# A change to a kernel

A Trainium2 kernel in raw Bass. Each change is traced through the code before it is run; then its result is given, and at the end why.

## The inputs

From the reference program:

~~~python
kernel_name = 'mk_seq_preln_d4_jaxref_r8_3e2077'
~~~

The reference program's inputs, by name, type and shape:

~~~text
L0_attn_x: float32 [16, 256, 128]
L0_attn_WQ: float32 [128, 128]
L0_attn_WK: float32 [128, 128]
L0_attn_WV: float32 [128, 128]
L0_attn_WO: float32 [128, 128]
L0_ffn_Wr: float32 [128, 8]
L0_ffn_br: float32 [8]
L0_ffn_W1: float32 [8, 128, 512]
L0_ffn_b1: float32 [8, 512]
L0_ffn_W2: float32 [8, 512, 128]
L0_ffn_b2: float32 [8, 128]
L1_attn_Wq: float32 [128, 128]
L1_attn_Wk: float32 [128, 128]
L1_attn_Wv: float32 [128, 128]
L1_attn_Wo: float32 [128, 128]
L1_ffn_g1: float32 [128]
L1_ffn_g2: float32 [128]
L1_ffn_Wq: float32 [128, 128]
L1_ffn_Wkc: float32 [32, 128]
L1_ffn_Wvc: float32 [32, 128]
L1_ffn_Wo: float32 [128, 128]
L1_ffn_Wr: float32 [8, 128]
L1_ffn_expert_bias: float32 [8]
L1_ffn_sW1: float32 [128, 128]
L1_ffn_sW2: float32 [128, 128]
L1_ffn_sW3: float32 [128, 128]
L1_ffn_eW1: float32 [8, 128, 128]
L1_ffn_eW2: float32 [8, 128, 128]
L1_ffn_eW3: float32 [8, 128, 128]
L2_attn_wqkv: float32 [128, 384]
L2_attn_wo: float32 [128, 128]
L2_ffn_n1_w: float32 [128]
L2_ffn_qkv_w: float32 [384, 128]
L2_ffn_o_w: float32 [128, 128]
L2_ffn_n2_w: float32 [128]
L2_ffn_gate_w: float32 [8, 128]
L2_ffn_up_w: float32 [512, 128]
L2_ffn_down_w: float32 [128, 512]
L3_attn_w_qkv: float32 [384, 128]
L3_attn_b_qkv: float32 [384]
L3_attn_w_out: float32 [128, 128]
L3_attn_b_out: float32 [128]
L3_ffn_qweights: int32 [6, 128, 128]
L3_ffn_scales: float32 [6, 128, 8]
L3_ffn_biases: float32 [6, 128]
L3_ffn_lora_a: float32 [6, 32, 128]
L3_ffn_lora_b: float32 [6, 128, 32]
L3_ffn_ln_gamma: float32 [3, 128]
L3_ffn_ln_beta: float32 [3, 128]
~~~

## The kernel

This version passes the check below. Parts that the changes do not touch are left out, as marked.

~~~python
from contextlib import ExitStack
import numpy as np
import concourse.bass as bass
from concourse import mybir
ALU = mybir.AluOpType
ACT = mybir.ActivationFunctionType
F32 = mybir.dt.float32
F32R = mybir.dt.float32r
BF16 = mybir.dt.bfloat16
U32 = mybir.dt.uint32
I32 = mybir.dt.int32
AX = mybir.AxisListType
P = 128
BATCH, SEQ = 16, 256
PAIR = 2
TOK = PAIR * SEQ
TILES = TOK // P
PASSES = BATCH // PAIR
HEADS, HD = 16, 8
GROUPS, QUAD = 4, 32
HPG = HEADS // GROUPS
V1 = HD + 1
V2 = 2 * V1
EXPERTS = 8
# ... lines 25 to 27 left out
MQH, MQD = 4, 32
MV1 = MQD + 1
BANKS = 4
SLOTS = 64
NEG = -1.0e30
RANK, QGROUP = 32, 16
LIN_EPS = 1e-5
CLIP = float(np.float32(1.0) - np.float32(1e-7))
# ... lines 36 to 47 stand in the diff
    "moe0": [("router", EXPERTS), ("rbias", EXPERTS), ("w1", EXPERTS * FF0), ("b1", EXPERTS * CH0),
             ("w2", EXPERTS * FF0), ("b2", P)],
# ... lines 50 to 59 left out
ONCE = ("masks", "lora")
LOADS = {"const": ("const",), "masks": ("masks",), "first": ("causal0",), "moe0": ("moe0",), "front": ("causal1", "mqa", "moe1"),
         "lora": ("lora",), "back": ("qlora", "linear"), "late": ("causal2", "mlp", "arccos")}
def columns():
    out, at = {}, 0
    for stage, parts in STAGES.items():
        first, names = at, {}
# ... lines 67 to 78 left out
    def __init__(self, sem, counts, ahead=0):
        self.sem, self.base, self.total, self.ahead = sem, {}, 0, ahead
# ... lines 81 to 83 left out
    def at(self, turn, stage, n=1):
        return turn.count(self.total, self.ahead + self.base[stage] + n)
# ... lines 86 to 89 left out
CAUSAL = ("causal0", "causal1", "causal2")
HEADED_STAGES = ("causal0", "causal1", "linear", "causal2")
ATTENTION = HEADED_STAGES + ("mqa", "arccos")
NORMS = {
# ... lines 94 to 107 left out
TWICE = ("mqa", "causal2")
# ... lines 109 to 113 left out
ESETS = PAIR * HPG
TRIOS = (3, 3, 2)
CSETS = GROUPS * len(TRIOS)
HEADW = SEQ + P
QSETS = PAIR * 2
WROWS = 2 * EXPERTS
UNITS = PAIR * 2
UHEADS = HEADS // 2
ARC_STEPS = 6
FSETS = EXPERTS * 2
REGION = 62688
# ... lines 125 to 132 left out
def weave(runs, halves):
    if runs:
        for half in halves:
# ... lines 136 to 139 left out
    for half in halves:
        for _ in half:
            pass
# ... lines 143 to 149 stand in the diff
class Region:
    def __init__(self, nc, ctx, name, size):
        self.nc, self.ctx, self.name, self.size = nc, ctx, name, size
        ctx.enter_context(nc.sbuf_tensor(f"{name}_region", [P, size // 4], F32))
        self.base = nc.sbuf_base - size
        self.v18 = ctx.enter_context(nc.sbuf_tensor(f"{name}_v18", [P, TILES, HEADS, V2], F32))
        self.ps = ctx.enter_context(nc.psum_tensor(f"{name}_ps", [P, BANKS, 512], F32))
# ... lines 157 to 162 left out
class Half:
    def __init__(self, region, name, parts, passes):
        nc = region.nc
        stages = {n for _, n in parts} | {"load"}
        self.front, self.region, self.passes = parts is FRONT, region, passes
# ... lines 168 to 176 left out
        def rounded(buf, shape, first=0):
            return nc.alloc_sbuf_tensor_at(f"{name}_{buf}", shape, F32R, offset=region.base + used[1] + 4 * first)
        used = [0, 0]
        def signal(sig, counts, ahead=0):
            mine = {s: n for s, n in counts.items() if s in stages}
            if not mine:
                return None
            slot = ALIKE.get(sig, sig)
            out = Signal(region.sem(slot), mine, region.spent.get(slot, ahead))
            region.spent[slot] = out.ahead + passes * out.total
            return out
        self.ps = region.ps
        self.x = sb("x", [P, TOK])
        self.z = sb("z", [P, TOK])
        self.xn = sb("xn", [P, TOK])
# ... lines 192 to 196 left out
        self.q4r, self.k4r = qkr[:, 0:GROUPS, :], qkr[:, GROUPS:, :]
        self.wbc = self.qk
        self.v18 = region.v18
        self.v9 = self.v18[:, :, :, 0:V1]
        if self.front:
# ... lines 202 to 204 left out
            scratch = sb("scratch", [P, 7 * TOK])
# ... lines 206 to 209 left out
        else:
            self.vs = sb("vs", [P, 2, UHEADS, V1])
            self.nsum = sb("nsum", [P, 2, UHEADS])
            scratch = sb("cosines", [P, 2 * 2 * UHEADS * SEQ])
# ... lines 214 to 221 left out
        self.parts["arccos"] = [] if self.front else [self.y[:], self.z[:], self.sq[:], self.cen[:]]
        self.recip = {s: scratch[:, 0:TOK] for s in HEADED_STAGES}
# ... lines 224 to 230 stand in the diff
            self.back_to_tok = self.qk[:, 4:8, :].rearrange("p a c -> p (a c)")
            self.slot_of = self.split_parts[:, :].rearrange("p (n c) -> p n c", c=SLOTS)
# ... lines 233 to 249 left out
        self.norm_sq = signal("norm_sq", {n: 1 for n in norms})
        self.norm_var = signal("norm_var", {n: 1 for n in norms})
# ... lines 252 to 266 stand in the diff
        self.max_pair = signal("max_pair", {s: 1 for s in CAUSAL + ("mqa",)})
# ... lines 268 to 276 stand in the diff
        self.den_ps = signal("den_ps", {s: 1 for s in HEADED_STAGES + ("arccos",)})
        self.den_ln = signal("den_ln", {s: 1 for s in HEADED_STAGES + ("arccos",)})
        self.rden_ready = signal("rden_ready", {s: 1 for s in HEADED_STAGES + ("arccos",)})
        self.den_step = signal("den_step", {"mqa": 2 * PAIR})
        self.y_ready = signal("y_ready", {"mqa": PAIR})
# ... lines 282 to 289 left out
        self.gap_ready = signal("gap_ready", {"moe1": 1})
        self.gap_exp = signal("gap_exp", {"moe1": 1})
# ... lines 292 to 302 left out
        self.wT_ps = signal("wT_ps", {"moe1": 1})
# ... lines 304 to 313 left out
        self.arc_raw = signal("arc_raw", {"arccos": 2})
        self.arc_sq = signal("arc_sq", {"arccos": 2})
        self.arc_norm_ps = signal("arc_norm_ps", {"arccos": 2})
# ... lines 317 to 330 left out
def build(nc, x_dram, w_dram, qw_dram, out_dram):
    cols, width = columns()
    with ExitStack() as ctx:
        def sb(name, shape, dt=F32):
            return ctx.enter_context(nc.sbuf_tensor(name, shape, dt))
        def sem(name):
            return ctx.enter_context(nc.semaphore(name))
        skip = cols["const"][0]
# ... lines 339 to 345 stand in the diff
        weff_int = nc.alloc_sbuf_tensor_at("weff_int", [P, 6 * P], I32, offset=nc.sbuf_base - 4 * 6 * P)
        ident_bf, mask_q, before_bf = (sb(n, [P, P], BF16) for n in ("ident_bf", "mask_q", "before_bf"))
# ... lines 348 to 351 left out
        handed = [sb(f"handed{i}", [P, TOK]) for i in range(2)]
        one, two = Region(nc, ctx, "one", REGION), Region(nc, ctx, "two", REGION)
# ... lines 354 to 360 stand in the diff
            if stage in ONCE:
                return once_at(stage)[:, at - cols[stage][0]:at - cols[stage][0] + n]
            return wts[:, at - skip:at - skip + n]
        def C(name):
            return W("const", name)
# ... lines 366 to 376 left out
        def weights_of(s):
            return loaded[group[s]], 16 * len(LOADS[group[s]])
# ... lines 379 to 381 left out
        def centre_bank(n):
            return 3 if n in TWICE else 0
        def norm_pe(pe, h, turn, n):
            src, _, centred, _, _, gain = NORMS[n]
# ... lines 386 to 397 left out
        def norm_act(act, h, turn, n):
            src, _, centred, eps, _, _ = NORMS[n]
# ... lines 400 to 425 left out
        def norm_dve(dve, h, turn, n):
            src, dst, centred, _, _, gain = NORMS[n]
# ... lines 428 to 452 left out
        def take_over_dve(dve, h, turn):
# ... lines 454 to 464 left out
            dve.wait_ge(h.resid.sem, h.resid.at(turn, "load"))
            nc.vector.tensor_copy(handed[0][:], handed[1][:]).then_inc(moved, 1)
        def rows(j, n):
            return slice(QUAD * j, QUAD * j + n)
        def values_pe(h, bank, w, n):
            for t in range(TILES):
                last = nc.tensor.matmul(h.ps[:, bank, t * n:(t + 1) * n], h.xn[:, t * P:(t + 1) * P], w,
                                        start=True, stop=True)
            last.then_inc(h.v_ps.sem, 1)
        def headed_project_pe(pe, h, turn, s):
# ... lines 475 to 538 stand in the diff
            return (b, 0, P, 0, GROUPS, js) if part == 0 else (b, 1, SEQ, 2 * (part - 1), 2, js)
        def max_pe(pe, h, turn, s):
            for m in range(MSETS):
                yield
                b, qt, keys, g0, ng, js = mset(m)
                if m == 0:
                    yield
                    pe.wait_ge(h.q_ready.sem, h.q_ready.at(turn, s, 2))
                    pe.wait_ge(h.k_ready.sem, h.k_ready.at(turn, s, 2))
                    pe.wait_ge(h.v_ready.sem, h.v_ready.at(turn, s))
# ... lines 549 to 573 left out
        def max_dve(dve, h, turn, s):
            for m in range(MSETS):
                yield
                b, qt, keys, g0, ng, js = mset(m)
# ... lines 578 to 582 left out
                into = max_columns(h, slice(2 * b + qt, 2 * b + qt + 1), 0)[:, 0, js, g0:g0 + ng]
# ... lines 584 to 595 left out
        def trio(e):
            g, i = e // len(TRIOS), e % len(TRIOS)
            first = sum(TRIOS[:i])
            return g, [(n // HPG, n % HPG) for n in range(first, first + TRIOS[i])]
        def causal_scores_pe(pe, h, turn, s):
            for e in range(CSETS + 1):
                yield
                if e < CSETS:
                    g, heads = trio(e)
# ... lines 605 to 624 left out
                    last.then_inc(h.score_ps.sem, 1)
                if e > 0:
                    yield from causal_pv_pe(pe, h, turn, s, e - 1)
        def causal_pv_pe(pe, h, turn, s, e):
            g, heads = trio(e)
            yield
            pe.wait_ge(h.probs_ready.sem, h.probs_ready.at(turn, s, e + 1))
            if e % len(TRIOS) == 0:
                if g > 0:
                    pe.wait_ge(h.part_ready.sem, h.part_ready.at(turn, s, g))
# ... lines 635 to 638 left out
            for k, (b, j) in enumerate(heads):
                last = nc.tensor.matmul(h.ps[rows(j, V2), 3, b * SEQ + P:(b + 1) * SEQ], h.v18[:, 2 * b + 1, GROUPS * j + g, :],
# ... lines 641 to 699 stand in the diff
                n = TRIOS[e % len(TRIOS)]
                if e % len(TRIOS) == 1 and e > 1:
# ... lines 702 to 704 left out
                act.wait_ge(h.score_ps.sem, h.score_ps.at(turn, s, e + 1))
                if e >= 2:
                    act.wait_ge(h.pv_ps.sem, h.pv_ps.at(turn, s, e - 1))
                nc.scalar.activation(h.probs[:, e % 2, 0:n * HEADW].rearrange("p (k c) -> p k c", c=HEADW),
                                     h.ps[:, 0:n, 0:HEADW], ACT.Exp, scale=float(HD) ** -0.5).then_inc(h.probs_ready.sem, 1)
        def causal_parts_dve(dve, h, turn, s):
# ... lines 711 to 737 stand in the diff
            dve.wait_ge(h.part_high.sem, h.part_high.at(turn, s, j + 1))
            split_dve(dve, h.ps[:, 3, :], h.part_hi, "p_low", h.split_parts[:, j * TOK:(j + 1) * TOK], h.part_ready)
        def headed_part_act(act, h, turn, s, j):
            yield
            act.wait_ge(h.pv_ps.sem, h.pv_ps.at(turn, s, (len(TRIOS) if s in CAUSAL else PAIR) * (j + 1)))
            if j > 0:
                act.wait_ge(h.part_ready.sem, h.part_ready.at(turn, s, j))
            high_act(act, h.ps[:, 3, :], h.part_hi, "p_sign", h.part_high)
# ... lines 746 to 758 stand in the diff
            nc.tensor.matmul(h.ps[:, 1, :], W(s, "o"), h.xn[:], start=True, stop=True).then_inc(h.o_ps.sem, 1)
        def heads_out_act(act, h, turn, s):
# ... lines 761 to 765 left out
            if s == "linear":
                nc.scalar.activation(recip, h.ps[:, 1, :], ACT.Ln, bias=C("lin_eps")).then_inc(h.den_ln.sem, 1)
# ... lines 768 to 796 left out
        def headed_act(act, h, turn, s):
            yield from headed_project_act(act, h, turn, s)
            if s in CAUSAL:
# ... lines 800 to 806 stand in the diff
        def headed_dve(dve, h, turn, s):
# ... lines 808 to 816 left out
        def mqa_norm_dve(dve, h, turn, s, b):
            heads, dims = MQH, MQD
            yield
            dve.wait_ge(h.pv_ps.sem, h.pv_ps.at(turn, s, QSETS // PAIR * (b + 1)))
            o = h.ps[:, 3, 0:2 * heads * (dims + 1)].rearrange("p (h d) -> p h d", d=dims + 1)
            r = h.rden[:, b, :].unsqueeze(2)
            nc.vector.tensor_copy(r, o[:, :, dims:]).then_inc(h.den_step.sem, 1)
# ... lines 824 to 844 left out
        def mqa_pe(pe, h, turn, s):
# ... lines 846 to 872 left out
            for e in range(QSETS + 1):
# ... lines 874 to 891 left out
                if e > 0:
# ... lines 893 to 897 left out
                    for i in range(2):
                        for qt in range(2):
                            c = (qt * MQH + 2 * jp + i) * MV1
                            for kt in range(2):
                                w = (i * 2 + kt) * SEQ + qt * P
                                last = nc.tensor.matmul(h.ps[:, 3, c:c + MV1], h.probs[:, (e - 1) % 2, w:w + P],
                                                        h.v33[:, 2 * b + kt, :], start=(kt == 0), stop=(kt == 1),
                                                        skip_group_check=True)
# ... lines 906 to 955 left out
                nc.tensor.matmul(h.ps[:, bank, :], C("blk8"), square[:], start=True, stop=True).then_inc(h.arc_norm_ps.sem, 1)
# ... lines 957 to 995 left out
        def arccos_pv_pe(pe, h, turn, s, u):
# ... lines 997 to 1007 left out
            last.then_inc(h.pv_ps.sem, 1)
        def arccos_act(act, h, turn, s):
            yield
            for i, (bias, ps_sig, raw, square) in enumerate((("bq", h.q_ps, h.y, h.sq), ("bk", h.k_ps, h.z, h.cen))):
                yield
                act.wait_ge(ps_sig.sem, ps_sig.at(turn, s))
                nc.scalar.activation(raw[:], h.ps[:, i, :], ACT.Identity, bias=W(s, bias)).then_inc(h.arc_raw.sem, 1)
                yield
                act.wait_ge(h.arc_raw.sem, h.arc_raw.at(turn, s, i + 1))
                nc.scalar.activation(square[:], raw[:], ACT.Square).then_inc(h.arc_sq.sem, 1)
            yield
            for i, rn in enumerate((h.sq, h.xn)):
# ... lines 1020 to 1022 left out
                nc.scalar.activation(rn[:], rn[:], ACT.Ln, scale=float(2 ** 20)).then_inc(h.arc_ln.sem, 1)
                yield
# ... lines 1025 to 1031 stand in the diff
                    yield
                    act.wait_ge(h.head_ps.sem, h.head_ps.at(turn, s, 2 * i + c + 1))
# ... lines 1034 to 1036 left out
            for u in range(UNITS):
                cosines = h.cosines[:, u % 2, :]
                for n, (func, scale, bias, in_table) in enumerate(steps):
# ... lines 1040 to 1047 left out
                    else:
                        nc.scalar.activation(cosines, cosines, func, scale=scale, bias=C(bias)).then_inc(h.arc_pass.sem, 1)
# ... lines 1050 to 1500 left out
                pe.wait_ge(h.norm_out.sem, h.norm_out.at(turn, "qlora"))
# ... lines 1502 to 1518 left out
                                 bias=W("qlora", "beta")[:, i:i + 1]).then_inc(h.gelu_ready.sem, 1)
        def block_dve(dve, h, turn, s):
# ... lines 1521 to 1528 left out
            out, done = (h.z, h.resid) if i < 2 else (h.y, h.lin_sum)
# ... lines 1530 to 1536 left out
        def table(name):
# ... lines 1538 to 1540 left out
        def run(eng, runs, stage_of, before_back=None):
            def half(h, parts, turn):
# ... lines 1543 to 1553 left out
        def _(sp):
            def load(s):
                first, end, _ = cols[s]
                into = once_at(s) if s in ONCE else wts[:, first - skip:end - skip]
                sp.dma_start(into, w_dram[:, first:end]).then_inc(loaded[group[s]], 16)
            def load_x(p, tokens):
                if not isinstance(p, Turn):
                    p = Turn(None, p)
                sp.wait_ge(one_front.resid.sem, one_front.resid.at(p, "load"))
# ... lines 1563 to 1572 left out
            for s in ("causal0", "moe0", "causal1", "mqa", "moe1"):
                load(s)
# ... lines 1575 to 1585 stand in the diff
                store(two_back, Turn(i, 0), bass.ds(i * TOK, TOK))
            for p in range(PASSES - 3, PASSES - 1):
# ... lines 1588 to 1591 left out
        def _(pool):
            for h in (one_front, two_front):
                nc.gpsimd.memset(h.v18[:], 1.0).then_inc(consts_ready, 1)
                nc.gpsimd.memset(h.negm[:], 0.0).then_inc(consts_ready, 1)
# ... lines 1596 to 1602 stand in the diff
                last = nc.tensor.matmul(two_back.ps[:, i // 4, i % 4 * P:(i % 4 + 1) * P],
                                        W("lora", "la")[0:RANK, i * P:(i + 1) * P],
# ... lines 1605 to 1611 stand in the diff
            pe.wait_ge(consts_ready, CONSTS)
            run(pe, PE_RUNS, {"norm": norm_pe, "causal": headed_pe, "linear": headed_pe, "mqa": mqa_pe, "moe0": moe0_pe,
                     "moe1": moe1_pe, "mlp": mlp_pe, "arccos": arccos_pe, "block": block_pe}, lora_pe)
        @block.scalar
        def _(act):
            act.wait_ge(loaded["const"], 16)
            act.wait_ge(consts_ready, CONSTS)
            run(act, ACT_RUNS, {"norm": norm_act, "causal": headed_act, "linear": headed_act, "mqa": mqa_act, "moe0": moe0_act,
                      "moe1": moe1_act, "mlp": mlp_act, "arccos": arccos_act, "block": block_act})
        def dequant_dve(dve):
# ... lines 1622 to 1624 left out
            nc.vector.tensor_scalar(weff[:], weff[:], 1.0 / 7.5, -1.0, ALU.mult, ALU.add).then_inc(dequant_step, 1)
            dve.wait_ge(dequant_step, 2)
            dve.wait_ge(loaded["lora"], 16)
            nc.vector.tensor_tensor(weff[:], weff[:], W("lora", "scale"), ALU.mult).then_inc(dequant_step, 1)
# ... lines 1629 to 1633 left out
        def _(dve):
# ... lines 1635 to 1637 left out
            nc.vector.tensor_copy(mask_q[:], W("masks", "mask_q")).then_inc(consts_ready, 1)
            nc.vector.tensor_copy(before_bf[:], W("masks", "before")).then_inc(consts_ready, 1)
            nc.vector.tensor_copy(max_rows[:], C("max_rows")).then_inc(consts_ready, 1)
            nc.vector.tensor_copy(ones_bf[:], W("masks", "ones")[:, 0:1]).then_inc(consts_ready, 1)
            for name in picks:
                nc.vector.tensor_copy(picks[name][:], C(name)).then_inc(consts_ready, 1)
            nc.vector.tensor_copy(expert_rows[:], C("expert_rows")).then_inc(consts_ready, 1)
# ... lines 1645 to 1649 left out
def _constants():
    p = np.arange(P)
    head, dim = p // HD, p % HD
# ... lines 1653 to 1655 left out
    den = np.zeros((P, HPG, P), np.float32)
    for first in (0, V1):
        den[QUAD * (head // HPG) + first + HD, head % HPG, p] = 1.0
# ... lines 1659 to 1664 stand in the diff
    keep = (~later.T).astype(np.float32)
    q_low, k_low, m_low, w_low = p % QUAD // 16, p % 16 // HD, p % 2, p % WROWS // EXPERTS
    p_low = (p % QUAD >= V1).astype(np.float32)
    def col(v):
        return np.broadcast_to(np.asarray(v, np.float32), (P,))[:, None]
    return {"ident": np.eye(P, dtype=np.float32), "blk8": (head[:, None] == head[None, :]).astype(np.float32),
# ... lines 1671 to 1674 left out
            "m_low": col(m_low), "m_sign": col(2 * m_low - 1),
            "p_low": col(p_low), "p_sign": col(2 * p_low - 1),
# ... lines 1677 to 1686 stand in the diff
    return w.transpose(1, 0, 2).reshape(w.shape[1], -1)
def _chunks(w):
    n, h, o = w.shape
    return w.reshape(n, h // P, P, o).transpose(2, 0, 1, 3).reshape(P, -1)
def kernel(**inputs):
# ... lines 1692 to 1699 stand in the diff
    b3 = a["L3_attn_b_qkv"]
    both = {n: np.concatenate([a[f"L1_ffn_e{n}"], a[f"L1_ffn_s{n}"][None]], 0) for n in ("W1", "W2", "W3")}
    parts = {
# ... lines 1703 to 1707 left out
        "causal1": headed(a["L1_attn_Wq"].T, a["L1_attn_Wk"].T, a["L1_attn_Wv"].T, a["L1_attn_Wo"].T),
        "mqa": {"g": a["L1_ffn_g1"][:, None], "q": a["L1_ffn_Wq"].T, "k": np.tile(a["L1_ffn_Wkc"].T, (1, MQH)),
# ... lines 1710 to 1716 stand in the diff
                "down": _chunks(a["L2_ffn_down_w"].T[None])},
        "arccos": {"q": qkv3[:, 0:P], "k": qkv3[:, P:2 * P], "v": qkv3[:, 2 * P:], "o": a["L3_attn_w_out"].T,
# ... lines 1719 to 1734 left out
~~~

## The check

Each version is built for the chip and then run in the instruction-level simulator with its race detector on. The run must end, and the outputs must be finite and agree with the reference within bounds. A version can fail by a data race, a semaphore race, a deadlock, NaN or inf, wrong values, a read of memory that it has not written, or a refusal by the build. The simulator fills memory that was never written with NaN and refuses most reads of bytes that still belong to an earlier tile.

## Change 1, to the kernel above

~~~diff
--- before.py
+++ after.py
@@ -36,12 +36,13 @@
 CLIP_LO = float(np.float32(-1.0) + np.float32(1e-7))
 GEO_POWER = -3.2
 LN_EXP = "natural_log_exp_and_others"
-HEADED = [("q", GROUPS * P), ("k", GROUPS * P), ("v", P), ("o", P)]
+HEADED = [("q", P), ("k", P), ("v", P), ("o", P)]
+SPLITS = ("q_of_high", "q_of_low", "k_of_high", "k_of_low")
 STAGES = {
     "masks": [("mask_q", P), ("before", P), ("ones", P)],
     "lora": [("scale", 6 * P), ("la", 6 * P), ("lb", 6 * P)],
     "const": [("ident", P), ("blk8", P), ("esel", GROUPS * P), ("keep_k", P), ("mean", P), ("centre", P),
-              ("den", HPG * P), ("dense", HPG * P),
+              ("den", HPG * P), ("dense", HPG * P), *((n, GROUPS * P) for n in SPLITS),
               ("max_rows", GROUPS), ("q_low", 1), ("q_sign", 1), ("k_low", 1), ("k_sign", 1), ("m_low", 1), ("m_sign", 1), ("w_low", 1), ("w_sign", 1), ("p_low", 1), ("p_sign", 1), ("expert_rows", EXPERTS),
               ("iota", SLOTS + 1), ("eps5", 1), ("eps6", 1), ("eps56", 1), ("half", 1), ("one", 1), ("ln1024", 1), ("lin_eps", 1)],
     "causal0": HEADED,
@@ -143,7 +144,7 @@
 def in_turn(parts, turn, stage_of):
     for kind, name in parts:
         yield from stage_of[kind](turn, name)
-ALIKE = {"rect_ready": "den_step", "full_ready": "y_ready", "arc_raw": "gap_ready", "arc_sq": "gap_exp", "arc_norm_ps": "wT_ps",
+ALIKE = {"rect_ready": "den_step", "token_keys": "y_ready", "arc_raw": "gap_ready", "arc_sq": "gap_exp", "arc_norm_ps": "wT_ps",
          "arc_floor": "chosen_ready", "arc_ln": "wT_high", "arc_rn": "wT_ready", "arc_unit": "place_ps", "cos_ready": "gate_ready",
          "head_ps": "xT_ps", "nsum_step": "xT_high", "vs_ready": "xT_ready", "lin_ps": "disp_ready", "gelu_ready": "xd_ps",
          "lin_sum": "xd_ready", "negm_clear": "hid_rest", "arc_pass": "dispw_ready"}
@@ -224,7 +225,9 @@
         self.recip["arccos"] = self.q4[:, 0, :]
         self.probs = scratch[:, 0:6 * TOK].rearrange("p (s c) -> p s c", s=2)
         self.high = scratch[:, 0:GROUPS * TOK].rearrange("p (g t) -> p g t", g=GROUPS)
-        self.rect = scratch[:, GROUPS * TOK:2 * GROUPS * TOK].rearrange("p (g t) -> p g t", g=GROUPS) if not self.front else None
+        if not self.front:
+            state = scratch[:, 14 * TOK:16 * TOK].rearrange("p (n b c) -> p n b c", n=4, b=PAIR)
+            self.rect, self.keys_tok, self.state_y, self.state_d = (state[:, n] for n in range(4))
         if self.front:
             self.tok_high, self.tok_low = qkr[:, 0, :], qkr[:, 1, :]
             self.slot_out = self.qk[:, 2:4, :].rearrange("p a c -> p (a c)")
@@ -252,15 +255,15 @@
         self.norm_ln = signal("norm_ln", {n: 2 if n in TWICE else 1 for n in norms})
         self.norm_rstd = signal("norm_rstd", {n: 2 if n in TWICE else 1 for n in norms})
         self.norm_out = signal("norm_out", {n: 2 if n in TWICE else 1 for n in norms})
-        self.q_ps = signal("q_ps", {s: 2 for s in HEADED_STAGES} | {"mqa": 1, "arccos": 1})
-        self.k_ps = signal("k_ps", {s: 2 for s in HEADED_STAGES} | {"mqa": 1, "arccos": 1})
-        self.v_ps = signal("v_ps", {s: 1 for s in ATTENTION})
-        self.q_high = signal("q_high", {s: 2 for s in HEADED_STAGES + ("arccos",)})
-        self.k_high = signal("k_high", {s: 2 for s in HEADED_STAGES + ("arccos",)})
-        self.rect_ready = signal("rect_ready", {"linear": 4})
+        self.q_ps = signal("q_ps", {s: 3 for s in HEADED_STAGES} | {"mqa": 1, "arccos": 1})
+        self.k_ps = signal("k_ps", {s: 4 if s == "linear" else 3 for s in HEADED_STAGES} | {"mqa": 1, "arccos": 1})
+        self.v_ps = signal("v_ps", {s: 2 if s == "linear" else 1 for s in ATTENTION})
+        self.q_split = signal("q_split", {s: 2 for s in HEADED_STAGES + ("arccos",)})
+        self.k_split = signal("k_split", {s: 2 for s in HEADED_STAGES + ("arccos",)})
+        self.rect_ready = signal("rect_ready", {"linear": 1})
         self.q_ready = signal("q_ready", {s: 2 for s in HEADED_STAGES + ("arccos",)} | {"mqa": 1})
         self.k_ready = signal("k_ready", {s: 2 for s in HEADED_STAGES + ("arccos",)} | {"mqa": 1})
-        self.v_ready = signal("v_ready", {s: 1 for s in ATTENTION})
+        self.v_ready = signal("v_ready", {s: 2 if s == "linear" else 1 for s in ATTENTION})
         self.max_ps = signal("max_ps", {s: MSETS for s in CAUSAL} | {"mqa": 2 * TILES})
         self.max_done = signal("max_done", {s: MSETS for s in CAUSAL} | {"mqa": 2 * TILES})
         self.negm_clear = signal("negm_clear", {"causal2": 1})
@@ -268,9 +271,9 @@
         self.negm_high = signal("negm_high", {s: 1 for s in CAUSAL + ("mqa",)})
         self.negm_ps = signal("negm_ps", {s: 1 for s in CAUSAL + ("mqa",)})
         self.negm_ready = signal("negm_ready", {s: 1 for s in CAUSAL + ("mqa",)})
-        self.score_ps = signal("score_ps", {s: CSETS for s in CAUSAL} | {"linear": 2 * ESETS, "mqa": QSETS, "arccos": 2 * UNITS})
+        self.score_ps = signal("score_ps", {s: CSETS for s in CAUSAL} | {"linear": ESETS, "mqa": QSETS, "arccos": 2 * UNITS})
         self.probs_ready = signal("probs_ready", {s: CSETS for s in CAUSAL} | {"linear": ESETS, "mqa": QSETS})
-        self.full_ready = signal("full_ready", {"linear": ESETS})
+        self.token_keys = signal("token_keys", {"linear": 1})
         self.pv_ps = signal("pv_ps", {s: CSETS for s in CAUSAL} | {"linear": ESETS, "mqa": QSETS, "arccos": UNITS})
         self.part_high = signal("part_high", {s: HPG for s in HEADED_STAGES})
         self.part_ready = signal("part_ready", {s: HPG for s in HEADED_STAGES} | {"arccos": UNITS})
@@ -339,7 +342,7 @@
         wts = sb("wts", [P, width - skip])
         wts_base = nc.sbuf_base - 4 * (width - skip)
         picks = {}
-        for n in ("den", "dense"):
+        for n in ("den", "dense") + SPLITS:
             first = cols["const"][2][n][0] - skip
             picks[n] = nc.alloc_sbuf_tensor_at(f"picks_{n}", [P, HPG * P], F32R, offset=wts_base + 4 * first)
         weff = sb("weff", [P, 6 * P])
@@ -354,7 +357,7 @@
         one_front, two_front = Half(one, "front", FRONT, PASSES - 1), Half(two, "front2", FRONT, 1)
         two_back, one_back = Half(two, "back", BACK, PASSES - 1), Half(one, "back2", BACK, 1)
         def once_at(s):
-            first = cols["arccos" if s == "masks" else "causal2"][0] - skip
+            first = cols["linear"][0] - skip + (cols["lora"][1] - cols["lora"][0] if s == "masks" else 0)
             return wts[:, first:first + cols[s][1] - cols[s][0]]
         def W(stage, name):
             at, n = cols[stage][2][name]
@@ -475,64 +478,90 @@
             yield
             pe.wait_ge(*weights_of(s))
             pe.wait_ge(h.norm_out.sem, h.norm_out.at(turn, s))
+            nc.tensor.matmul(h.ps[:, 0, :], W(s, "q"), h.xn[:], start=True, stop=True).then_inc(h.q_ps.sem, 1)
+            nc.tensor.matmul(h.ps[:, 1, :], W(s, "k"), h.xn[:], start=True, stop=True).then_inc(h.k_ps.sem, 1)
+            values_pe(h, 2, W(s, "v"), P)
+            if s == "linear":
+                for b in range(PAIR):
+                    last = nc.tensor.matmul(h.ps[:, 3, b * P:(b + 1) * P], h.xn[:, 2 * b * P:(2 * b + 1) * P], W(s, "k"),
+                                            start=True, stop=True)
+                last.then_inc(h.k_ps.sem, 1)
+            yield
+            pe.wait_ge(h.q_split.sem, h.q_split.at(turn, s, 2))
+            pe.wait_ge(h.k_split.sem, h.k_split.at(turn, s, 2))
+            pe.wait_ge(h.v_ready.sem, h.v_ready.at(turn, s))
+            if s == "linear":
+                pe.wait_ge(h.token_keys.sem, h.token_keys.at(turn, s))
+                pe.wait_ge(h.rect_ready.sem, h.rect_ready.at(turn, s))
+            if s in TWICE:
+                pe.wait_ge(h.norm_out.sem, h.norm_out.at(turn, s, 2))
+            spread_pe(h, 0, ("q_of_high", "q_of_low"), h.q_ps)
+            yield
+            pe.wait_ge(h.q_ready.sem, h.q_ready.at(turn, s, 2))
+            spread_pe(h, 2, ("k_of_high", "k_of_low"), h.k_ps)
+        def spread_pe(h, first, tables, done):
             for g in range(GROUPS):
-                if g == centre_bank(s) and s in TWICE:
-                    pe.wait_ge(h.norm_out.sem, h.norm_out.at(turn, s, 2))
-                last = nc.tensor.matmul(h.ps[:, g, :], W(s, "q")[:, g * P:(g + 1) * P], h.xn[:], start=True, stop=True)
+                for i, table in enumerate(tables):
+                    last = nc.tensor.matmul(h.ps[:, g, :], picks[table][:, g * P:(g + 1) * P], halves_of(h, first + i),
+                                            start=(i == 0), stop=(i == 1))
                 if g % 2:
-                    last.then_inc(h.q_ps.sem, 1)
-            yield
-            for g in range(GROUPS):
-                if g % 2 == 0:
-                    yield
-                    pe.wait_ge(h.q_ready.sem, h.q_ready.at(turn, s, g // 2 + 1))
-                last = nc.tensor.matmul(h.ps[:, g, :], W(s, "k")[:, g * P:(g + 1) * P], h.xn[:], start=True, stop=True)
-                if g % 2:
-                    last.then_inc(h.k_ps.sem, 1)
-            yield
-            pe.wait_ge(h.k_ready.sem, h.k_ready.at(turn, s, 1))
-            values_pe(h, 0, W(s, "v"), P)
+                    last.then_inc(done.sem, 1)
+        def halves_of(h, n):
+            return h.split_parts[:, n * TOK:(n + 1) * TOK]
         def high_act(act, ps, high, sign, done):
             nc.scalar.activation(high.bitcast(F32R), ps, ACT.Copy, scale=C(sign)).then_inc(done.sem, 1)
         def split_dve(dve, ps, high, low, out, done):
             nc.vector.scalar_tensor_tensor(out=out, in0=ps, scalar=C(low), in1=high, op0=ALU.mult, op1=ALU.subtract)\
                 .then_inc(done.sem, 1)
         def headed_project_act(act, h, turn, s):
-            for i, (ps_sig, sign, high) in enumerate(((h.q_ps, "q_sign", h.q_high), (h.k_ps, "k_sign", h.k_high))):
-                yield
-                for c in range(2):
-                    two = slice(2 * c, 2 * c + 2)
-                    yield
-                    act.wait_ge(ps_sig.sem, ps_sig.at(turn, s, c + 1))
-                    if s == "linear":
-                        nc.scalar.activation(h.rect[:, two, :], h.ps[:, two, :], ACT.Relu).then_inc(h.rect_ready.sem, 1)
-                        yield
-                        act.wait_ge(h.rect_ready.sem, h.rect_ready.at(turn, s, 2 * i + c + 1))
-                        high_act(act, h.rect[:, two, :], h.high[:, two, :], sign, high)
-                    else:
-                        high_act(act, h.ps[:, two, :], h.high[:, two, :], sign, high)
+            rounded = ACT.Relu if s == "linear" else ACT.Copy
+            for i, (ps_sig, split) in enumerate(((h.q_ps, h.q_split), (h.k_ps, h.k_split))):
+                yield
+                act.wait_ge(ps_sig.sem, ps_sig.at(turn, s))
+                nc.scalar.activation(halves_of(h, 2 * i), h.ps[:, i, :], rounded).then_inc(split.sem, 1)
             yield
             act.wait_ge(h.v_ps.sem, h.v_ps.at(turn, s))
-            values = h.ps[:, 0, :].rearrange("p (h d) -> p h d", d=HD)
+            values = h.ps[:, 2, :].rearrange("p (h d) -> p h d", d=HD)
             nc.scalar.activation(h.v18[:].rearrange("p t h (c d) -> p (t h) c d", c=2)[:, :, :, 0:HD],
                                  values.unsqueeze(2).broadcast_to([P, TILES * HEADS, 2, HD]), ACT.Copy).then_inc(h.v_ready.sem, 1)
+            if s == "linear":
+                yield
+                act.wait_ge(h.k_ps.sem, h.k_ps.at(turn, s, 2))
+                nc.scalar.activation(h.keys_tok, h.ps[:, 3, 0:PAIR * P].rearrange("p (b c) -> p b c", b=PAIR), ACT.Relu)\
+                    .then_inc(h.token_keys.sem, 1)
+            for ps_sig, into, ready in ((h.q_ps, h.q4r, h.q_ready), (h.k_ps, h.k4r, h.k_ready)):
+                yield
+                act.wait_ge(ps_sig.sem, ps_sig.at(turn, s, 3 if s == "linear" and ps_sig is h.k_ps else 2))
+                nc.scalar.activation(into[:, 0:2, :], h.ps[:, 0:2, :], ACT.Copy).then_inc(ready.sem, 1)
         def headed_project_dve(dve, h, turn, s):
-            src = h.rect if s == "linear" else h.ps
-            yield
-            yield from split_queries_dve(dve, h, turn, s, src)
-            yield
-            yield from split_keys_dve(dve, h, turn, s, src)
+            for i, split in enumerate((h.q_split, h.k_split)):
+                yield
+                dve.wait_ge(split.sem, split.at(turn, s, 1))
+                if s == "linear":
+                    nc.vector.scalar_tensor_tensor(out=halves_of(h, 2 * i + 1), in0=h.ps[:, i, :], scalar=0.0,
+                                                   in1=halves_of(h, 2 * i).bitcast(F32), op0=ALU.max, op1=ALU.subtract)\
+                        .then_inc(split.sem, 1)
+                else:
+                    nc.vector.tensor_tensor(halves_of(h, 2 * i + 1), h.ps[:, i, :], halves_of(h, 2 * i).bitcast(F32), ALU.subtract)\
+                        .then_inc(split.sem, 1)
+            if s == "linear":
+                nc.vector.tensor_scalar(h.rect, h.ps[:, 0, :].rearrange("p (b t c) -> p b t c", b=PAIR, t=2)[:, :, 1, :],
+                                        0.0, None, ALU.max).then_inc(h.rect_ready.sem, 1)
+            for ps_sig, into, ready in ((h.q_ps, h.q4r, h.q_ready), (h.k_ps, h.k4r, h.k_ready)):
+                yield
+                dve.wait_ge(ps_sig.sem, ps_sig.at(turn, s, 4 if s == "linear" and ps_sig is h.k_ps else 3))
+                nc.vector.tensor_copy(into[:, 2:4, :], h.ps[:, 2:4, :]).then_inc(ready.sem, 1)
         def split_queries_dve(dve, h, turn, s, src):
             for c in range(2):
                 two = slice(2 * c, 2 * c + 2)
                 yield
-                dve.wait_ge(h.q_high.sem, h.q_high.at(turn, s, c + 1))
+                dve.wait_ge(h.q_split.sem, h.q_split.at(turn, s, c + 1))
                 split_dve(dve, src[:, two, :], h.high[:, two, :], "q_low", h.q4r[:, two, :], h.q_ready)
         def split_keys_dve(dve, h, turn, s, src):
             for c in range(2):
                 two = slice(2 * c, 2 * c + 2)
                 yield
-                dve.wait_ge(h.k_high.sem, h.k_high.at(turn, s, c + 1))
+                dve.wait_ge(h.k_split.sem, h.k_split.at(turn, s, c + 1))
                 split_dve(dve, src[:, two, :], h.high[:, two, :], "k_low", h.k4r[:, two, :], h.k_ready)
         def mset(m):
             b, part, js = m // 6, m // 2 % 3, slice(2 * (m % 2), 2 * (m % 2) + 2)
@@ -641,59 +670,54 @@
                                         h.probs[:, e % 2, k * HEADW + SEQ:(k + 1) * HEADW],
                                         start=False, stop=True, skip_group_check=True)
             last.then_inc(h.pv_ps.sem, 1)
-        def diagonal_at(g, t):
-            return slice(t * TOK + g * P, t * TOK + (g + 1) * P)
-        def full_at(g):
-            return slice(2 * TOK + g * P, 2 * TOK + (g + 1) * P)
+        def diagonal_at(j, t):
+            return slice(t * TOK + j * P, t * TOK + (j + 1) * P)
         def linear_scores_pe(pe, h, turn, s):
             for e in range(ESETS + 1):
-                yield
                 if e < ESETS:
-                    b, j = e % PAIR, e // PAIR
-                    r = rows(j, QUAD)
+                    b, g = e % PAIR, e // PAIR
+                    yield
                     if e > 0:
-                        yield
                         pe.wait_ge(h.probs_ready.sem, h.probs_ready.at(turn, s, e))
                     else:
                         pe.wait_ge(h.q_ready.sem, h.q_ready.at(turn, s, 2))
                         pe.wait_ge(h.k_ready.sem, h.k_ready.at(turn, s, 2))
-                        pe.wait_ge(h.v_ready.sem, h.v_ready.at(turn, s))
-                    tile0, tile1 = slice(b * SEQ, b * SEQ + P), slice(b * SEQ + P, (b + 1) * SEQ)
-                    for bank, kt, qt in ((0, tile0, tile0), (1, tile1, tile1), (2, tile0, tile1)):
-                        if bank == 2 and e > 0:
-                            yield
-                            pe.wait_ge(h.full_ready.sem, h.full_ready.at(turn, s, e))
-                        for g in range(GROUPS):
-                            last = nc.tensor.matmul(h.ps[:, bank, g * P:(g + 1) * P], h.k4r[r, g, kt], h.q4r[r, g, qt],
-                                                    start=True, stop=True, skip_group_check=True)
-                        if bank > 0:
-                            last.then_inc(h.score_ps.sem, 1)
+                    for first in range(2):
+                        for j in range(HPG):
+                            t = (first + j) % 2
+                            tile = slice(b * SEQ + t * P, b * SEQ + (t + 1) * P)
+                            last = nc.tensor.matmul(h.ps[:, t, j * P:(j + 1) * P], h.k4r[rows(j, QUAD), g, tile],
+                                                    h.q4r[rows(j, QUAD), g, tile], start=True, stop=True, skip_group_check=True)
+                    last.then_inc(h.score_ps.sem, 1)
+                if e == 0:
+                    for b in range(PAIR):
+                        last = nc.tensor.matmul(h.ps[:, 2, b * HEADS * V1:(b + 1) * HEADS * V1], h.keys_tok[:, b, :],
+                                                h.v9[:, 2 * b, :, :], start=True, stop=True)
+                    last.then_inc(h.v_ps.sem, 1)
                 if e > 0:
                     yield from linear_pv_pe(pe, h, turn, s, e - 1)
         def clear_ps(bank):
             nc.tensor.matmul(bank, ident_bf[:], zero_bf[:].broadcast_to([P, TOK]), start=True, stop=False,
                              skip_group_check=True)
         def linear_pv_pe(pe, h, turn, s, e):
-            b, j = e % PAIR, e // PAIR
+            b, g = e % PAIR, e // PAIR
             yield
             pe.wait_ge(h.probs_ready.sem, h.probs_ready.at(turn, s, e + 1))
-            pe.wait_ge(h.full_ready.sem, h.full_ready.at(turn, s, e + 1))
             if b == 0:
-                if j > 0:
-                    pe.wait_ge(h.part_ready.sem, h.part_ready.at(turn, s, j))
+                if g > 0:
+                    pe.wait_ge(h.part_ready.sem, h.part_ready.at(turn, s, g))
                 clear_ps(h.ps[:, 3, :])
-            pw = h.probs[:, e % 2, :]
-            for g in range(GROUPS):
-                hd = HPG * g + j
-                out = h.ps[rows(g, V2), 3, b * SEQ:(b + 1) * SEQ]
-                first, second = h.v18[:, 2 * b, hd, :], h.v18[:, 2 * b + 1, hd, :]
-                nc.tensor.matmul(out[:, 0:P], first, pw[:, diagonal_at(g, 0)], start=False, stop=False,
-                                 skip_group_check=True)
-                nc.tensor.matmul(out[:, P:SEQ], first, pw[:, full_at(g)], start=False, stop=False,
-                                 skip_group_check=True)
-                last = nc.tensor.matmul(out[:, P:SEQ], second, pw[:, diagonal_at(g, 1)], start=False, stop=True,
-                                        skip_group_check=True)
+            for t in range(2):
+                for j in range(HPG):
+                    last = nc.tensor.matmul(h.ps[rows(j, V2), 3, b * SEQ + t * P:b * SEQ + (t + 1) * P],
+                                            h.v18[:, 2 * b + t, GROUPS * j + g, :], h.probs[:, e % 2, diagonal_at(j, t)],
+                                            start=False, stop=True, skip_group_check=True)
             last.then_inc(h.pv_ps.sem, 1)
+        def linear_state_pe(pe, h, turn, s, bank, state):
+            for b in range(PAIR):
+                last = nc.tensor.matmul(h.ps[:, bank, b * SEQ + P:(b + 1) * SEQ], state[:, b, :], h.rect[:, b, :],
+                                        start=False, stop=(b == 1), skip_group_check=True)
+            return last
         def causal_exp_act(act, h, turn, s):
             for e in range(CSETS):
                 yield
@@ -711,27 +735,33 @@
             for g in range(GROUPS - 1):
                 yield
                 yield from headed_part_dve(dve, h, turn, s, g)
-        def linear_full_act(act, h, turn, s):
-            for e in range(ESETS):
-                yield
-                act.wait_ge(h.score_ps.sem, h.score_ps.at(turn, s, 2 * e + 2))
-                if e >= 2:
-                    act.wait_ge(h.pv_ps.sem, h.pv_ps.at(turn, s, e - 1))
-                nc.scalar.activation(h.probs[:, e % 2, 2 * TOK:], h.ps[:, 2, :], ACT.Copy).then_inc(h.full_ready.sem, 1)
-                if e >= PAIR and e % PAIR == 0:
-                    yield from headed_part_act(act, h, turn, s, e // PAIR - 1)
+        def linear_parts_act(act, h, turn, s):
+            for g in range(HPG - 1):
+                yield from headed_part_act(act, h, turn, s, g)
         def linear_mask_dve(dve, h, turn, s):
             keep = C("keep_k").unsqueeze(1).broadcast_to([P, 2 * GROUPS, P])
             for e in range(ESETS):
                 yield
-                dve.wait_ge(h.score_ps.sem, h.score_ps.at(turn, s, 2 * e + 1))
+                dve.wait_ge(h.score_ps.sem, h.score_ps.at(turn, s, e + 1))
                 if e >= 2:
                     dve.wait_ge(h.pv_ps.sem, h.pv_ps.at(turn, s, e - 1))
                 nc.vector.tensor_tensor(h.probs[:, e % 2, 0:2 * TOK].rearrange("p (n q) -> p n q", q=P),
                                         h.ps[:, 0:2, :].rearrange("p b (g q) -> p (b g) q", q=P), keep, ALU.mult)\
                     .then_inc(h.probs_ready.sem, 1)
+                if e == 1:
+                    yield
+                    linear_state_dve(dve, h, turn, s)
                 if e >= PAIR and e % PAIR == 0:
                     yield from headed_part_dve(dve, h, turn, s, e // PAIR - 1)
+        def linear_state_dve(dve, h, turn, s):
+            dve.wait_ge(h.v_ps.sem, h.v_ps.at(turn, s, 2))
+            state = h.ps[:, 2, 0:PAIR * HEADS * V1].rearrange("p (n d) -> p n d", d=V1)
+            own = C("blk8").unsqueeze(1).broadcast_to([P, PAIR, P]).rearrange("p b (h d) -> p b h d", d=HD)
+            each = state.rearrange("p (b h) d -> p b h d", b=PAIR)
+            nc.vector.tensor_tensor(h.state_y.rearrange("p b (h d) -> p b h d", d=HD), each[:, :, :, 0:HD], own, ALU.mult)
+            nc.vector.tensor_tensor(h.state_d.rearrange("p b (h d) -> p b h d", d=HD),
+                                    each[:, :, :, HD:V1].broadcast_to([P, PAIR, HEADS, HD]), own, ALU.mult)\
+                .then_inc(h.v_ready.sem, 1)
         def headed_part_dve(dve, h, turn, s, j):
             yield
             dve.wait_ge(h.pv_ps.sem, h.pv_ps.at(turn, s, (len(TRIOS) if s in CAUSAL else PAIR) * (j + 1)))
@@ -746,13 +776,18 @@
         def heads_out_pe(pe, h, turn, s):
             yield
             pe.wait_ge(h.part_ready.sem, h.part_ready.at(turn, s, UNITS if s == "arccos" else HPG))
+            if s == "linear":
+                pe.wait_ge(h.v_ready.sem, h.v_ready.at(turn, s, 2))
             for bank, pick, done in ((1, "den", h.den_ps), (0, "dense", h.yT_ps)):
                 for j in range(HPG):
                     if s == "arccos":
                         part, chosen = h.parts[s][j], picks[pick][:, j * P:(j + 1) * P].bitcast(F32)
                     else:
                         part, chosen = h.split_parts[:, j * TOK:(j + 1) * TOK], picks[pick][:, j * P:(j + 1) * P]
-                    last = nc.tensor.matmul(h.ps[:, bank, :], chosen, part, start=(j == 0), stop=(j == HPG - 1))
+                    last = nc.tensor.matmul(h.ps[:, bank, :], chosen, part, start=(j == 0),
+                                            stop=(j == HPG - 1 and s != "linear"), skip_group_check=True)
+                if s == "linear":
+                    last = linear_state_pe(pe, h, turn, s, bank, h.state_d if pick == "den" else h.state_y)
                 last.then_inc(done.sem, 1)
             yield
             pe.wait_ge(h.yT_ready.sem, h.yT_ready.at(turn, s))
@@ -800,7 +835,7 @@
                 yield from max_act(act, h, turn, s)
                 yield from causal_exp_act(act, h, turn, s)
             else:
-                yield from linear_full_act(act, h, turn, s)
+                yield from linear_parts_act(act, h, turn, s)
             yield
             yield from headed_part_act(act, h, turn, s, HPG - 1)
             yield from heads_out_act(act, h, turn, s)
@@ -1025,7 +1060,7 @@
                 table(LN_EXP)
                 act.wait_ge(h.arc_ln.sem, h.arc_ln.at(turn, s, i + 1))
                 nc.scalar.activation(rn[:], rn[:], ACT.Exp, scale=-0.5, bias=C("ln1024")).then_inc(h.arc_rn.sem, 1)
-            for i, (sign, high) in enumerate((("q_sign", h.q_high), ("k_sign", h.k_high))):
+            for i, (sign, high) in enumerate((("q_sign", h.q_split), ("k_sign", h.k_split))):
                 yield
                 for c in range(2):
                     two = slice(2 * c, 2 * c + 2)
@@ -1575,11 +1610,10 @@
             load_x(0, slice(2 * TOK, 3 * TOK))
             load("lora")
             sp.dma_start(weff_int[:], qw_dram).then_inc(qint_loaded, 16)
-            for s in ("qlora", "linear"):
-                load(s)
+            load("qlora")
             sp.wait_ge(weff_ready, 1)
             sp.sem_inc(wait_carrier)
-            for s in ("causal2", "mlp", "arccos"):
+            for s in ("linear", "causal2", "mlp", "arccos"):
                 load(s)
             with sp.Fori(0, PASSES - 3) as i:
                 load_x(Turn(i, 1), bass.ds(i * TOK + 3 * TOK, TOK))
@@ -1596,7 +1630,7 @@
                 nc.gpsimd.memset(h.v33[:], 1.0).then_inc(consts_ready, 1)
             nc.gpsimd.memset(zero_bf[:], 0.0).then_inc(consts_ready, 1)
             nc.gpsimd.memset(spare[:], 0.0).then_inc(out_stored, 16)
-        CONSTS = 15
+        CONSTS = 19
         def lora_pe(pe):
             pe.wait_ge(loaded["lora"], 16)
             for i in range(6):
@@ -1605,7 +1639,6 @@
                                         W("lora", "lb")[0:RANK, i * P:(i + 1) * P], start=True, stop=True)
             last.then_inc(lora_ps, 1)
             pe.wait_ge(weff_ready, 1)
-            pe.wait_ge(*weights_of("qlora"))
         @block.tensor
         def _(pe):
             pe.wait_ge(loaded["const"], 16)
@@ -1659,6 +1692,10 @@
     dense = np.zeros((P, HPG, P), np.float32)
     for first in (0, V1):
         dense[QUAD * (head // HPG) + first + dim, head % HPG, p] = 1.0
+    splits = {n: np.zeros((P, GROUPS, P), np.float32) for n in SPLITS}
+    for i in range(QUAD // HD):
+        for n, mine in (("q_of_high", i < 2), ("q_of_low", i >= 2), ("k_of_high", i % 2 == 0), ("k_of_low", i % 2 == 1)):
+            splits[n][p, head % GROUPS, QUAD * (head // GROUPS) + HD * i + dim] = float(mine)
     later = (p[None, :] > p[:, None])
     zero = np.zeros((P, P), np.float32)
     mask_q = np.where(later, NEG, 0.0).astype(np.float32)
@@ -1677,10 +1714,8 @@
             "w_low": col(w_low), "w_sign": col(2 * w_low - 1),
             "expert_rows": (p[:, None] % EXPERTS == np.arange(EXPERTS)[None, :]).astype(np.float32),
             "iota": np.tile(np.arange(SLOTS + 1, dtype=np.float32), (P, 1)), "eps5": col(1e-5), "eps6": col(1e-6), "eps56": col(1e-11),
-            "half": col(0.5), "one": col(1.0), "ln1024": col(np.log(1024.0)), "lin_eps": col(LIN_EPS), "den": den.reshape(P, -1), "dense": dense.reshape(P, -1)}
-def _quadrants(w, rows_first):
-    heads = w.reshape(P, HPG, GROUPS, HD).transpose(0, 2, 1, 3) if rows_first else w.reshape(P, GROUPS, HPG, HD)
-    return np.tile(heads[:, :, :, None, :], (1, 1, 1, QUAD // HD, 1)).reshape(P, GROUPS * P)
+            "half": col(0.5), "one": col(1.0), "ln1024": col(np.log(1024.0)), "lin_eps": col(LIN_EPS), "den": den.reshape(P, -1), "dense": dense.reshape(P, -1),
+            **{n: t.reshape(P, -1) for n, t in splits.items()}}
 def _rows(v):
     return np.broadcast_to(v.reshape(1, -1), (P, v.size))
 def _side(w):
@@ -1692,8 +1727,8 @@
     import concourse.bacc as bacc
     from concourse.bass_utils import run_bass_kernel_spmd
     a = {k: np.asarray(v) for k, v in inputs.items()}
-    def headed(q, k, v, o, rows_first=True):
-        return {"q": _quadrants(q, rows_first), "k": _quadrants(k, rows_first), "v": v, "o": o}
+    def headed(q, k, v, o):
+        return {"q": q, "k": k, "v": v, "o": o}
     def tall(w):
         return np.concatenate([w, np.zeros((P - w.shape[0], w.shape[1]), w.dtype)], 0)
     qkv2, lin, qkv3 = a["L2_ffn_qkv_w"].T, a["L2_attn_wqkv"], a["L3_attn_w_qkv"].T
@@ -1710,7 +1745,7 @@
                 "v": a["L1_ffn_Wvc"].T, "o": a["L1_ffn_Wo"].T},
         "moe1": {"g": a["L1_ffn_g2"][:, None], "router": a["L1_ffn_Wr"].T, "rbias": _rows(a["L1_ffn_expert_bias"]),
                  **{n.lower(): _side(both[n].transpose(0, 2, 1)) for n in ("W1", "W3", "W2")}},
-        "linear": headed(lin[:, 0:P], lin[:, P:2 * P], lin[:, 2 * P:], a["L2_attn_wo"], rows_first=False),
+        "linear": headed(lin[:, 0:P], lin[:, P:2 * P], lin[:, 2 * P:], a["L2_attn_wo"]),
         "causal2": {"g": a["L2_ffn_n1_w"][:, None],
                     **headed(qkv2[:, 0:P], qkv2[:, P:2 * P], qkv2[:, 2 * P:], a["L2_ffn_o_w"].T)},
         "mlp": {"g": a["L2_ffn_n2_w"][:, None], "router": a["L2_ffn_gate_w"].T, "up": a["L2_ffn_up_w"].T,
~~~

### Trace

1. Hunks in order.
   - HEADED shrinks to 128-column q, k, v, o. Four SPLITS tables of 512 columns join "const".
   - ALIKE puts `token_keys` on the `y_ready` slot.
   - `rect`, `keys_tok`, `state_y`, `state_d` sit at scratch 14·TOK to 16·TOK (back only).
   - Signal counts change: `q_ps` 3, `k_ps` 3 or 4, `v_ps` and `v_ready` 2 for linear, `score_ps` ESETS.
   - `picks` gains four F32R tables and CONSTS goes 15→19.
   - `once_at` moves lora and masks to the columns from linear's start.
   - Projection is rebuilt: plain q/k/v, split into high/low halves in `split_parts`, then spread by table matmuls over banks 0 to 3.
   - Linear scores use diagonal tiles only, plus a state matmul in bank 2 and a state term in `heads_out_pe`.
   - SP loads linear after `weff_ready`; `lora_pe` loses its qlora wait. Host tables and layouts follow.

2. Constants. The loop `for name in picks: ... then_inc(consts_ready, 1)` now runs 6 times instead of 2: four more, so 15+4=19 agrees. Each copy rounds in place at `wts_base + 4 * first`, the bytes of `C(name)`, after the const load. PE and ACT wait CONSTS before using them. Operand widths agree: HPG·P = GROUPS·P = 512.

3. Spread arithmetic. `splits[n][p, head % GROUPS, QUAD * (head // GROUPS) + HD * i + dim]` sends head 4j+g to group g, rows 32j. Row blocks for q are hi,hi,lo,lo and for k hi,lo,hi,lo, so one K=32 product sums all four cross terms. `v18[..., GROUPS * j + g, :]` and `dense[QUAD*(head//HPG)..., head%HPG]` select the same head, linear now included. The dropped `rows_first=False` is therefore consistent with the new linear loops.

4. Projection order for linear. PE writes bank 0 (q_ps 1), bank 1 (k_ps 1), bank 2 (v_ps 1), bank 3 (k_ps 2). ACT reads 0, 1, 2, 3. DVE reads 0 and 1 for the low halves and 0 again for `rect`. Before spreading q, PE waits q_split 2, k_split 2, v_ready 1, token_keys 1 and rect_ready 1; every bank reader is covered. After q_ps 2 and 3 ACT and DVE copy banks 0-1 and 2-3; PE waits q_ready 2 before spreading k. For linear, k_ps then reaches 3 and 4, exactly the values waited for. Other stages reach 2 and 3. Could the two increments of `q_split` be confused? ACT's is first and DVE's waits on it, so 2 means both.

5. TWICE stage causal2: does something write bank 3 before `norm_out` 2? Plain projections touch banks 0 to 2 only, and the wait stands before `spread_pe(h, 0, ...)`. That hazard closes.

6. Legality of the low-half op: `in0=h.ps[:, i, :]` is PSUM and `in1` is SBUF, one PSUM tensor only. For linear, (ps max 0) − high is correct with immediate 0.0. The spread matmul pairs F32R with F32R; projections and state pair F32 with F32. `split_parts` holds 4·TOK, matching halves 0 to 3. Its layout relative to `xn` stands in left-out lines; its later use as four parts gives room for all four halves.

7. State space: scratch on the back half is 2·2·8·256 = 8192 = 16·TOK columns. Four arrays of 2·128 make 1024 = 2·TOK, ending at 16·TOK. `probs` ends at 6·TOK and `recip` at TOK, so neither meets it. Other aliases between are left out.

8. State maths. `keys_tok[:, b]` uses `xn` columns 2bP, tile 0 of item b; `v9[:, 2*b]` is the same tile, with ones in column 8. Output is 2·144=288 columns in bank 2. The blk8 mask leaves same-head blocks; `rect` is tile 1's relu(q), and the result lands in columns b·256+128 onward. Those queries need all of tile 0, which the old full block supplied; diagonal tiles remain masked by `keep_k`. Denominator column 8 is broadcast over d. Right.

9. Linear trips. e=0: PE waits q_ready 2 and k_ready 2, so bank 2 is already evacuated; scores go to banks 0 and 1, state follows as v_ps 2. e=1: PE waits probs_ready 1, scores, then pv 0. DVE masks e=1, then waits v_ps 2, already posted. e=2: DVE waits pv_ps 1, masks, then part 0 waits pv_ps 2 and ACT's high. PE's pv 2 waits probs_ready 3 and part_ready 1, both from DVE in that order. e=7 gives probs_ready 8; pv_ps 8 feeds part 3 after the loop. No cycle appears. The slot e%2 is guarded by pv_ps e−1.

10. `linear_state_dve` has two writes with one increment on the second. Does `v_ready` 2 cover the first? The Trainium skill calls VectorE a strict FIFO and has its next op start after the pipeline flush; the two ops do not read each other, and `.then_inc` sits on the later. Bank 2 has no later writer inside this stage.

11. `heads_out_pe`: j=0 starts the bank, the rest add, and state matmuls add with start=False into columns whose bits are already set. Banks 0 and 1 were last read by mask 7, which precedes part_ready 4.

12. Scores across row tiles: order is (j0,bank0),(j1,bank1),(j2,bank0),(j3,bank1),(j0,bank1)... The skill's PSUM page warns that different row tiles writing one bank at once collide, and that software must keep them apart. Here j3 and the next j0 both go to bank 1 with nothing but queue order between. Columns are disjoint and all are on one engine, so no byte race follows; it is a real chip exposure. Whether the simulator models overlapping row tiles is not shown.

13. Loads. The columns from linear's start hold lora (2304) and masks (384); the SP wait on `weff_ready` precedes the linear load, so earlier readers are done. Whether 2688 columns fit from linear's start depends on the left-out mlp and arccos entries. qlora is loaded before the wait; its columns relative to linear's are left out as well.

14. The removed `pe.wait_ge(*weights_of("qlora"))`: does anything else order qlora reads? `headed_project_pe` waits weights_of("linear"), which is `loaded["back"]` at 32, both loads. If qlora's first use follows linear, that closes it; a norm wait could too, but those lines are left out. No printed line shows an unguarded read.

15. Weighing: waits, banks, counts and arithmetic close. The riskiest new access is the spread over banks still being read, closed by q_split, k_split, v_ready, token_keys and rect_ready. Residual doubts are the row-tile sharing of a bank, first, and the qlora wait, second. The forecast is a pass.

Verdict before the run: it passes the check (chance of passing: 64 in 100).

### Result

The version failed with a data race.

~~~text
PsumBankConflict: PSUM bank conflict (core 0): PE WRITE(two_ps) and the earlier PE WRITE(two_ps) both use PSUM bank 4, partitions 0-31, and nothing orders them: the earlier instruction is PE instruction #2015 and engine PE is only synchronized with PE instructions through #2014. PSUM collision: two Tensor Engine matmuls from different row tiles (stationary operands at SBUF partitions 0 and 64, tiling mode 32x128) write the same PSUM bank quadrant (partitions 0-127 and 0-127) without ordering. The PE array runs different row tiles of one tiling mode concurrently; on trn2 this is NRT error 1004 (PSUM_COLLISION) at 4 or more fp32 columns per matmul and silently wrong sums at 1-2 columns.
Prior Instruction I-2650 :  PE Matmult wait:S[two_k_ready]>=R[PE_tmp_2637] out=[dt.float32@two_ps_set:[[2048, 128], [1, 128]]] in=[dt.float32r@back_qkr_120_set:[[4096, 32], [1, 128]], dt.float32r@back_qkr_120_set+2048:[[4096, 32], [1, 128]]] start_tensor_calc=True stop_tensor_calc=True tile_size=(32, 128) tile_position=(0, 0) 
Current Instruction I-2652 :  PE Matmult out=[dt.float32@two_ps_set+256:[[2048, 128], [1, 128]]] in=[dt.float32r@back_qkr_120_set+262144:[[4096, 32], [1, 128]], dt.float32r@back_qkr_120_set+264192:[[4096, 32], [1, 128]]] start_tensor_calc=True stop_tensor_calc=True tile_size=(32, 128) tile_position=(64, 0) 
~~~

## Trying a fix

Step 12 found this fault. The message's pair, SBUF partitions 0 and 64, is `j` = 0 and 2, both with `t` = 0: bank 0 of `two_ps`, counted as bank 4. The repair gives each bank one row tile per set, without added waits.

~~~diff
--- before.py
+++ after.py
@@ -676,5 +676,5 @@
             for e in range(ESETS + 1):
                 if e < ESETS:
-                    b, g = e % PAIR, e // PAIR
+                    c, g = e % 2, e // 2
                     yield
                     if e > 0:
@@ -683,10 +683,10 @@
                         pe.wait_ge(h.q_ready.sem, h.q_ready.at(turn, s, 2))
                         pe.wait_ge(h.k_ready.sem, h.k_ready.at(turn, s, 2))
-                    for first in range(2):
-                        for j in range(HPG):
-                            t = (first + j) % 2
-                            tile = slice(b * SEQ + t * P, b * SEQ + (t + 1) * P)
-                            last = nc.tensor.matmul(h.ps[:, t, j * P:(j + 1) * P], h.k4r[rows(j, QUAD), g, tile],
-                                                    h.q4r[rows(j, QUAD), g, tile], start=True, stop=True, skip_group_check=True)
+                    for n in range(TILES):
+                        tile = slice(n * P, (n + 1) * P)
+                        for k in range(2):
+                            r = rows(2 * c + k, QUAD)
+                            last = nc.tensor.matmul(h.ps[:, k, tile], h.k4r[r, g, tile], h.q4r[r, g, tile],
+                                                    start=True, stop=True, skip_group_check=True)
                     last.then_inc(h.score_ps.sem, 1)
                 if e == 0:
@@ -701,15 +701,16 @@
                              skip_group_check=True)
         def linear_pv_pe(pe, h, turn, s, e):
-            b, g = e % PAIR, e // PAIR
+            c, g = e % 2, e // 2
             yield
             pe.wait_ge(h.probs_ready.sem, h.probs_ready.at(turn, s, e + 1))
-            if b == 0:
+            if c == 0:
                 if g > 0:
                     pe.wait_ge(h.part_ready.sem, h.part_ready.at(turn, s, g))
                 clear_ps(h.ps[:, 3, :])
-            for t in range(2):
-                for j in range(HPG):
-                    last = nc.tensor.matmul(h.ps[rows(j, V2), 3, b * SEQ + t * P:b * SEQ + (t + 1) * P],
-                                            h.v18[:, 2 * b + t, GROUPS * j + g, :], h.probs[:, e % 2, diagonal_at(j, t)],
+            for n in range(TILES):
+                for k in range(2):
+                    j = 2 * c + k
+                    last = nc.tensor.matmul(h.ps[rows(j, V2), 3, n * P:(n + 1) * P],
+                                            h.v18[:, n, GROUPS * j + g, :], h.probs[:, e % 2, diagonal_at(n, k)],
                                             start=False, stop=True, skip_group_check=True)
             last.then_inc(h.pv_ps.sem, 1)
~~~

Each set now takes two heads of a group over all four tiles: bank 0 holds row tile 2c, bank 1 row tile 2c+1. The next set waits for `probs_ready`, hence for the mask's read of both banks. Eight sets, two per part, every count and the mask layout stay. The product with the values follows the same indices. Later faults the first one hid, such as a qlora or left-out alias race, are the remaining risk; a pass is likelier. Chance of passing: 77 in 100.

The patched version passed the check.

The run confirms that the reported bank conflict is gone and that the check passes; the patched version was not run on a chip. The patch cures the fault: within a set, bank `k` takes only row tile 2c+k, and the `probs_ready` wait parts the sets. It gives up the choice of four heads of one item per set; counts and diagonal tiles stay. By the rule, waits for completion in `linear_scores_pe` between row tiles sharing a bank would also do; no run tried them. No run tested the hunks singly.

## Why change 1 failed

The deciding rule stands in the message and on the PSUM page of the Trainium skill: different row tiles of one tiling mode run concurrently, so software must order their writes to one bank and quadrant. At 128 fp32 columns per matmul the measured error 1004 applies, so the fault is real on a chip too.

In the original kernel `linear_scores_pe` kept one `j` per set, with `probs_ready` and `full_ready` waits before another row tile reused its banks.

The trace in hindsight. Step 12 held the cause and let it go: "Columns are disjoint and all are on one engine, so no byte race follows". It then left open whether the simulator models overlapping row tiles, though the rule it had cited puts the ordering on software; the run reports the conflict as a data race. It argued from j3 and the next j0 on bank 1, a real second pair; the reported pair, j0 and j2, comes earlier in its own list.

Step 15 then wrote "waits, banks, counts and arithmetic close" and ranked the spread as the riskiest new access, contradicting step 12, though it kept the row-tile sharing as its first residual doubt. The removed block, one `j` per set, showed what had kept row tiles apart.

Step 10 leaned on the pipeline flush, which spaces the starts of instructions and is no data-visibility fence. The patched version keeps those two writes with one increment, and it does not restore the qlora wait doubted in step 14; it passed the check with both as they were.

To carry over. When a change issues matmuls from different row tiles of one tiling mode, list each one's row tile, PSUM bank and quadrants, and require a wait for the earlier one's completion or an explicit drain between them where two different row tiles write one bank and quadrant. Disjoint columns and TensorE queue order do not supply it.
